# A change to a kernel

A Trainium2 kernel in raw Bass. Each change is traced through the code before it is run; then its result is given, and at the end why.

## The inputs

From the reference program:

~~~python
kernel_name = 'mk_recurrent_d1_jaxref_r8_b968c3'
_drawn_inputs = setup_inputs
def setup_inputs(seed: int=0):
    np.random.seed(seed)
    _w = jnp.asarray
    def _L0_attn_setup():
        import jax, jax.numpy as jnp
        import numpy as np
        H, P, N, DM = (32, 64, 64, 128)
        DI = H * P
        TH = H * (N // 2)
        DPROJ = 2 * DI + 2 * N + H + TH + H
        def _rms(x, w, eps=1e-05):
            return x * jax.lax.rsqrt(jnp.mean(x * x, -1, keepdims=True) + eps) * w
        key = jax.random.key(seed)
        ks = jax.random.split(key, 5)
        return {'u': jax.random.normal(ks[0], (2, 256, DM), jnp.float32), 'in_proj_w': jax.random.normal(ks[1], (DPROJ, DM), jnp.float32) * (1.0 / np.sqrt(DM)), 'dt_bias': jax.random.normal(ks[2], (H,), jnp.float32), 'A_log': jnp.log(jax.random.uniform(ks[3], (H,), jnp.float32, 1.0, 16.0)), 'D': jnp.ones((H,), jnp.float32), 'B_norm_w': jnp.ones((N,), jnp.float32), 'C_norm_w': jnp.ones((N,), jnp.float32), 'B_bias': jnp.ones((H, N), jnp.float32), 'C_bias': jnp.ones((H, N), jnp.float32), 'norm_w': jnp.ones((DI,), jnp.float32), 'out_proj_w': jax.random.normal(ks[4], (DM, DI), jnp.float32) * (1.0 / np.sqrt(DI))}
    _L0_attn_in = _L0_attn_setup()
    def _L0_ffn_setup():
        import jax, jax.numpy as jnp
        import numpy as np
        FP8_E4M3_MAX = 448.0
        def fake_quant_fp8(t):
            amax = jnp.max(jnp.abs(t))
            scale = FP8_E4M3_MAX / jnp.maximum(amax, 1e-12)
            q = (t * scale).astype(jnp.float8_e4m3fn).astype(jnp.float32)
            return q / scale
        key = jax.random.key(seed)
        k1, k2, k3 = jax.random.split(key, 3)
        d_in, d_out = (128, 128)
        x = jax.random.normal(k1, (4, 1024, d_in), dtype=jnp.float32)
        weight = jax.random.normal(k2, (d_out, d_in), dtype=jnp.float32) * (1.0 / np.sqrt(d_in))
        bias = jax.random.normal(k3, (d_out,), dtype=jnp.float32) * 0.01
        return {'x': x, 'weight': weight, 'bias': bias}
    _L0_ffn_in = _L0_ffn_setup()
    _d = {'L0_attn_u': _L0_attn_in['u'], 'L0_attn_in_proj_w': _L0_attn_in['in_proj_w'], 'L0_attn_dt_bias': _L0_attn_in['dt_bias'], 'L0_attn_A_log': _L0_attn_in['A_log'], 'L0_attn_D': _L0_attn_in['D'], 'L0_attn_B_norm_w': _L0_attn_in['B_norm_w'], 'L0_attn_C_norm_w': _L0_attn_in['C_norm_w'], 'L0_attn_B_bias': _L0_attn_in['B_bias'], 'L0_attn_C_bias': _L0_attn_in['C_bias'], 'L0_attn_norm_w': _L0_attn_in['norm_w'], 'L0_attn_out_proj_w': _L0_attn_in['out_proj_w'], 'L0_ffn_weight': _L0_ffn_in['weight'], 'L0_ffn_bias': _L0_ffn_in['bias']}
    _x0 = _d['L0_attn_u']
    _d['L0_attn_u'] = jax.random.normal(jax.random.fold_in(jax.random.key(seed), 1), (4, 1024, 128), dtype=_x0.dtype)
    del _x0
    return _d
def setup_inputs(seed=0):
    import zlib
    import numpy as np
    out = dict(_drawn_inputs(seed))
    spreads = {'L0_attn_D': (1.0, 0.6),
     'L0_attn_B_norm_w': (1.0, 0.6),
     'L0_attn_C_norm_w': (1.0, 0.6),
     'L0_attn_B_bias': (1.0, 0.6),
     'L0_attn_C_bias': (1.0, 0.6),
     'L0_attn_norm_w': (1.0, 0.2)}
    factors = {'L0_ffn_bias': 8.0}
    for name, (base, spread) in spreads.items():
        noise = np.random.default_rng([zlib.crc32(name.encode()), seed]).standard_normal(out[name].shape)
        drawn = base * np.exp(spread * noise) if base else spread * noise
        out[name] = jnp.asarray(drawn.astype(out[name].dtype))
    for name, factor in factors.items():
        out[name] = (out[name] * factor).astype(out[name].dtype)
    return out
~~~

## The kernel

This version passes the check below. Parts that the changes do not touch are left out, as marked.

~~~python
from contextlib import ExitStack
import concourse.bass as bass
from concourse import mybir
F32 = mybir.dt.float32
BF16 = mybir.dt.bfloat16
FP8 = mybir.dt.float8e4
ALU = mybir.AluOpType
ACT = mybir.ActivationFunctionType
AX = mybir.AxisListType
P = 128
H, HD, N, DM = 32, 64, 64, 128
DI = H * HD
BATCH, L = 4, 1024
TOK = BATCH * L
NC = TOK // P
CS = 4
ST = CS * P
NS = TOK // ST
NQ = H // 4
NP = H // 2
SPB = L // ST
EPS = 1e-5
PI = 3.14159274
TWO_PI = 6.283185
# ... lines 25 to 30 stand in the diff
def prepare(nc, K, dram, scratch, cum_stored):
    u, w_in, dt_bias, a_log, d_skip, b_norm, c_norm, b_bias, c_bias, norm_w, w_out, ffn_w, ffn_b = dram
    xn_d, tc_d, bc_d, cum_d = scratch
    with ExitStack() as ctx:
        def sb(name, shape, dt=F32):
            return ctx.enter_context(nc.sbuf_tensor(name, shape, dt))
        def sem(name):
            return ctx.enter_context(nc.semaphore(name))
        ps = [ctx.enter_context(nc.psum_tensor(f"a_ps{i}", [P, 512], F32)) for i in range(6)]
        ps_bf = [ctx.enter_context(nc.psum_tensor(f"a_psbf{i}", [P, 8, P], BF16)) for i in range(2)]
# ... lines 41 to 43 left out
        tcT = sb("a_tcT", [P, TOK])
# ... lines 45 to 61 left out
        wnc = sb("a_wnc", [P, 1])
# ... lines 63 to 68 stand in the diff
        consts = sem("a_consts")
# ... lines 70 to 79 left out
        pe_m = sem("a_pe_m")
# ... lines 81 to 86 stand in the diff
        ident = K["ident"]
        @block.sync
        def _(sp):
# ... lines 90 to 118 left out
            sp.wait_ge(v_m, 2)
            sp.dma_start(xn_d.rearrange("s p t -> p s t"), xnT[:].rearrange("p (s t) -> p s t", s=NS)).then_inc(stored, 16)
            sp.dma_start(tc_d.rearrange("s p t -> p s t"), tcT[:].rearrange("p (s t) -> p s t", s=NS)).then_inc(stored, 16)
            sp.wait_ge(v_m, 5)
# ... lines 123 to 130 stand in the diff
            n = [0]
            def link(ins):
                n[0] += 1
                ins.then_inc(pch, 1)
                pool.wait_ge(pch, n[0])
            link(nc.gpsimd.memset(ident[:], 0.0))
            link(nc.gpsimd.affine_select(out=ident[:], in_=ident[:], compare_op=ALU.not_equal, fill=1.0, base=0,
                                         pattern=[[-1, P]], channel_multiplier=1))
# ... lines 139 to 153 left out
            link(nc.gpsimd.affine_select(out=K["mask"][:].rearrange("p (c t) -> p c t", c=CS),
                                         in_=K["mask"][:].rearrange("p (c t) -> p c t", c=CS), compare_op=ALU.is_ge,
                                         fill=MASKED, base=0, pattern=[[0, CS], [1, P]], channel_multiplier=-1))
            link(nc.gpsimd.memset(sel[:], 0.0))
            for i in range(3):
                link(nc.gpsimd.affine_select(out=sel[:], in_=sel[:], compare_op=ALU.not_equal, fill=1.0,
                                             base=-32 * i, pattern=[[-1, H]], channel_multiplier=1))
            link(nc.gpsimd.tensor_copy(K["pick"][0:3 * H, :].rearrange("k (h d) -> k h d", d=P),
                                       bcast(sel[:].unsqueeze(2), [3 * H, H, P])))
            link(nc.gpsimd.memset(K["cols"][:, 0:1], PI / 2))
            link(nc.gpsimd.memset(K["cols"][:, 1:2], MAGIC))
            link(nc.gpsimd.memset(K["goes_on"][:], 1.0))
            for i in range(BATCH):
# ... lines 167 to 178 stand in the diff
        groups.append([stage2[:, 0:P], stage2[0:2 * H, 9 * P:10 * P], stage2[:, 10 * P:11 * P], prm[0:80, :]])
        for g in range(2):
            groups.append([stage2[:, (1 + 4 * g + i) * P:(2 + 4 * g + i) * P] for i in range(4)])
# ... lines 182 to 186 left out
        def _(pe):
# ... lines 188 to 247 left out
            for i in range(2):
                nc.tensor.matmul(ps[2 + i][:], mats[:, 0, :], s[2][:, 512 * i:512 * i + 512], start=True, stop=True)
                last = nc.tensor.matmul(ps[4 + i][:], ones[:, 0:P], s[2][:, 512 * i:512 * i + 512], start=True, stop=True)
            last.then_inc(pe_m, 1)
            pe.wait_ge(v_m, 7)
            for i in range(2):
                n = 512 - H * i
                nc.tensor.matmul(ps[i][:], mats[:, 1, :], s[1][:, 512 * i:512 * i + 512], start=True, stop=False)
                last = nc.tensor.matmul(ps[i][:, 0:n], mats[:, 2, :], s[1][:, 512 * i + H:512 * i + H + n], start=False, stop=True)
            last.then_inc(pe_m, 1)
            pe.wait_ge(v_m, 8)
            for g in range(4):
                if g >= 2:
# ... lines 261 to 266 stand in the diff
            if g < 8:
                return [copy(K["w_zx"][:, 512 * g:512 * g + 512], b[:])]
            if g == 8:
                return [copy(wbc[:], b[:, 0:P]), copy(wdl[:], b[:, P:P + 64]), copy(K["w_ffn"][:], b[:, 2 * P:3 * P]),
# ... lines 271 to 273 left out
        def _(dve):
            n = [0]
            def link(ins):
                n[0] += 1
                ins.then_inc(dch, 1)
                dve.wait_ge(dch, n[0])
# ... lines 280 to 392 left out
            link(nc.vector.tensor_scalar(K["dec"][:], s[2][:], -1.0, None, ALU.add))
            dve.sem_inc(for_act, 1)
            link(nc.vector.tensor_tensor(s[1][:], s[1][:], K["dec"][:], ALU.subtract))
            link(nc.vector.tensor_scalar(s[0][:], s[0][:], 0.0, None, ALU.max))
            link(nc.vector.tensor_scalar(s[3][:], s[3][:], 1.0, None, ALU.add))
            link(nc.vector.reciprocal(s[3][:], s[3][:]))
# ... lines 399 to 406 stand in the diff
            link(nc.vector.tensor_tensor(v3[2], v3[0], one_h(1), ALU.mult))
            dve.sem_inc(v_m, 1)
            dve.wait_ge(pe_m, 3)
# ... lines 410 to 413 left out
            link(nc.vector.tensor_tensor(v3[3], v3[3], bcast(cbb[:].unsqueeze(1), [P, NC, H]), ALU.add))
            dve.sem_inc(v_m, 1)
            dve.wait_ge(pe_m, 4)
            for i in range(2):
# ... lines 418 to 423 stand in the diff
                    q = slice(64 * j, 64 * j + 64)
                    link(nc.vector.tensor_copy(dt3[q, 16 * i:16 * i + 16, :],
                                               ps[4 + i][q, :].rearrange("p (c r j) -> p c r j", r=NP, j=2)[:, :, :, j]))
            c0 = s[0][:].rearrange("p (c h) -> p c h", h=H)
            for i in range(3):
                part = cum3[:, :, H * i:H * i + H]
                link(nc.vector.tensor_copy(part, c0))
# ... lines 431 to 440 stand in the diff
            for g in range(4):
                dve.wait_ge(pe_m, 6 + g)
                nc.vector.tensor_copy(K["cumT"][0:3 * H, 1024 * g:1024 * g + 1024],
                                      ps_bf[g % 2][0:3 * H].rearrange("p c t -> p (c t)")).then_inc(v_m, 1)
        @block.scalar
        def _(act):
            n = [0]
            def link(ins):
                n[0] += 1
                ins.then_inc(ach, 1)
                act.wait_ge(ach, n[0])
# ... lines 452 to 483 left out
            for g in range(1, 8, 2):
                act.wait_ge(w_t, NG + 20 + g + 1)
                nc.scalar.activation(tmp[:, 512 * g:512 * g + 512], ps[g % 4][:], ACT.Copy, scale=wnc[:, 0:1]).then_inc(w_a, 1)
            act.wait_ge(for_act, 3)
            link(nc.scalar.activation(rowb[:, H:2 * H], rowb[:, H:2 * H], ACT.Exp))
            link(nc.scalar.activation(s[3][:].rearrange("p (c h) -> p c h", h=H),
# ... lines 490 to 500 stand in the diff
    with ExitStack() as ctx:
        def sb(name, shape, dt=F32):
            return ctx.enter_context(nc.sbuf_tensor(name, shape, dt))
        def sem(name):
            return ctx.enter_context(nc.semaphore(name))
        def bank(name):
            return ctx.enter_context(nc.psum_tensor(name, [P, 512], F32))
        R = [bank("r0"), bank("r1")]
# ... lines 509 to 511 left out
        Yp = [bank("y0"), bank("y1")]
# ... lines 513 to 519 left out
        tri = sb("tri", [P, 3, ST])
        trig = sb("trig", [P, 2, 2, ST])
        part = sb("part", [P, 4, ST])
# ... lines 523 to 535 stand in the diff
        tc_loaded, xn_loaded, bc_loaded = sem("tc_loaded"), sem("xn_loaded"), sem("bc_loaded")
        cum_loaded = sem("cum_loaded")
        dup = [sem("dup0"), sem("dup1")]
        u_ready, bt_ready, x_ready, eb_ready = sem("u_ready"), sem("bt_ready"), sem("x_ready"), sem("eb_ready")
        st_ready, z_ready, out_ready, ssq_ready = sem("st_ready"), sem("z_ready"), sem("out_ready"), sem("ssq_ready")
        d_ready, s_ready, y_ready = sem("d_ready"), sem("s_ready"), sem("y_ready")
        e_ready, m_ready = sem("e_ready"), sem("m_ready")
        rounded, turned, absd = sem("rounded"), sem("turned"), sem("absd")
# ... lines 544 to 551 stand in the diff
        mags_done = sem("mags_done")
        block = ctx.enter_context(nc.Block())
        def at(per, t, k):
            return t * per + max(k, 0) + 1
        def live(t, q):
            return t * NQ + q < NS * NQ
        T1, T2, T3, T4, T8 = NQ, 2 * NQ, 3 * NQ, 4 * NQ, 8 * NQ
# ... lines 559 to 565 stand in the diff
                    sp.dma_start(bcs[64 * j:64 * j + 64, t % 2, 0:4:2, :], src).then_inc(bc_loaded, 16)
# ... lines 567 to 577 left out
                                         tri[32 * h:32 * h + 32, d:3:2 - d, :]).then_inc(dup[p], 16)
# ... lines 579 to 585 stand in the diff
            for t in range(NS):
                more = t + 1 < NS
                for q in range(NQ):
                    if q == 1 and more:
                        sp.wait_ge(part_ready, at(T8, t, 0))
# ... lines 591 to 598 left out
                    if q == NQ - 1 and more:
                        sp.wait_ge(d_ready, at(T4, t, T4))
                        load_cum(t + 1)
                    if live(t, q + 2):
# ... lines 603 to 609 stand in the diff
        @block.tensor
        def _(pe):
            for s in (u_ready, bt_ready, x_ready, eb_ready, st_ready, z_ready, out_ready, ssq_ready, d_ready, s_ready, y_ready):
                pe.sem_inc(s, 1)
# ... lines 614 to 616 left out
            def x_by_token(t, q, i):
                for c in range(2):
                    last = nc.tensor.matmul(R[i][:, 256 * c:256 * c + 256], xns[:, (t + q // NQ) % 2, (2 * i + c) * P:(2 * i + c + 1) * P],
# ... lines 620 to 629 left out
                nc.tensor.matmul(Dp[:], K["ident_bf"][:], K["mask"][:], start=True, stop=False, skip_group_check=True)
                nc.tensor.matmul(Dp[:], K["pick"][:, head * P:head * P + P], K["cumT"][:, tt * ST:tt * ST + ST],
                                 start=False, stop=True, skip_group_check=True).then_inc(d_ready, 1)
# ... lines 633 to 636 left out
                nc.tensor.matmul(Dp[:], K["pick"][0:3 * H, first:first + P],
                                 K["cumT"][0:3 * H, t * ST:t * ST + ST], start=True, stop=True).then_inc(eb_ready, 1)
# ... lines 639 to 648 left out
            def project(t, q, chunks):
                if q == 0 and chunks[0] == 0:
                    pe.wait_ge(acc_done, at(1, t, 0))
                    nc.tensor.matmul(Op[:], K["zeros_bf"][:], K["mask"][:], start=True, stop=False, skip_group_check=True)
                pe.wait_ge(yt_ready, at(T2, t, 2 * q + 2))
                for c in chunks:
                    k = slice(c * P, c * P + P)
                    for p in range(2):
                        last = nc.tensor.matmul(Op[:, k], yT[:, p, k], K["w_o"][:, (2 * q + p) * P:(2 * q + p + 1) * P],
# ... lines 658 to 666 left out
            pe.wait_ge(turned, at(T1, 0, 2))
            for i in range(2):
# ... lines 669 to 677 stand in the diff
            for t in range(NS):
                for q in range(NQ):
                    par = q % 2
                    tn = t if q < NQ - 1 else t + 1
# ... lines 682 to 686 left out
                    if q == 0:
                        pe.wait_ge(ssq_taken, at(1, t, 0))
                    pe.wait_ge(bw_ready, at(T2, t, 2 * q + 2))
                    for c in range(CS):
                        for p in range(2):
# ... lines 692 to 698 stand in the diff
                    scores(t, q, 1)
                    exponents(t, q, t, 3)
                    if live(t, q + 1):
# ... lines 702 to 710 left out
                    pe.wait_ge(hch, at(9 * NQ, t, 9 * q + 9))
                    if live(t, q + 1):
                        x_by_token(t, q + 1, 1)
                    if q > 0:
# ... lines 715 to 727 stand in the diff
                        for c in range(CS):
# ... lines 729 to 735 stand in the diff
                            for j in range(2):
                                rows = slice(64 * j, 64 * j + 64)
                                last = nc.tensor.matmul(Yp[p][rows, k], hs[rows, c, p, :], ce[rows, p, k],
# ... lines 739 to 742 left out
                    pe.wait_ge(rot_ready, at(T4, t, 4 * q + 8))
                    for p in range(2):
# ... lines 745 to 751 stand in the diff
                project(t, NQ - 1, range(CS))
                pe.wait_ge(sqa_ready, at(T2, t, T2))
                pe.wait_ge(e_ready, at(T4, t, T4 + 2 if live(t, NQ) else T4))
                for c in range(CS):
                    last = nc.tensor.matmul(Dp[:, c:c + 1], sqa[:, c * P:c * P + P], K["ones"][:, 0:1],
                                            start=True, stop=True)
# ... lines 758 to 780 stand in the diff
                if w == 0 and f == 0:
                    dve.wait_ge(dup[p], t * (DUP * NQ) + DUP * (q + 1))
                    if q % NQ == 0 and p == 0:
                        dve.wait_ge(bc_loaded, (t + (q // NQ + 1)) * BC_LOADS)
# ... lines 785 to 797 left out
            def scores(t, q, h):
                dve.wait_ge(e_ready, at(T4, t, 4 * q + h + 1))
                dve.wait_ge(s_ready, at(T4, t, 4 * q + h + 1))
                dve.wait_ge(y_ready, at(T2, t, 2 * q - 1 + h // 2))
# ... lines 802 to 809 stand in the diff
                        rotation(0, 0, p, w, f)
# ... lines 811 to 813 left out
            for t in range(NS):
                def state(t, q, c):
                    dve.wait_ge(hch, at(9 * NQ, t, 9 * q + 1 + 2 * c))
                    for p in range(2):
                        dst = hs[:, c + 1, p, :] if c < CS - 1 else K["carry"][:, 2 * q + p, :]
# ... lines 819 to 821 left out
                for q in range(NQ):
# ... lines 823 to 825 left out
                    nc.vector.tensor_scalar(hs[:, 0, :, :], K["carry"][:, 2 * q:2 * q + 2, :], K["goes_on"][:, t:t + 1],
                                            None, ALU.mult).then_inc(hch, 1)
# ... lines 828 to 838 left out
                    state(t, q, 2)
# ... lines 840 to 848 stand in the diff
                        rotation(t, q + 1, 1, 0, 1)
# ... lines 850 to 864 stand in the diff
                        dve.wait_ge(xn_loaded, (t + 1) * 16)
                        for i, op in enumerate((ALU.max, ALU.min)):
                            nc.vector.tensor_reduce(K["mags"][:, t * 2 + i:t * 2 + i + 1], xns[:, t % 2, :], AX.X, op).then_inc(mags_done, 1)
                    if live(t, q + 1):
                        scores(t, q + 1, 0)
# ... lines 870 to 876 stand in the diff
                act.wait_ge(sin_ready, at(T3, t, 3 * q))
                nc.scalar.activation(rnd[:], R[0][:], ACT.Identity, bias=K["cols"][:, 1:2]).then_inc(rounded, 1)
            def sines(t, q, first=False):
                act.wait_ge(turned, at(T1, t, q + 1))
# ... lines 881 to 886 left out
                act.wait_ge(absd, at(T1, t, q + 1))
                act.wait_ge(part_ready, at(T8, t, 8 * q))
                nc.scalar.activation(tri[:, 2, :], rnd[:], ACT.Sin, scale=-TWO_PI, bias=K["cols"][:, 0:1]).then_inc(sin_ready, 1)
            def decays(t, q, h):
# ... lines 891 to 896 stand in the diff
                nc.scalar.activation(sq[:, p, :], yT[:, p, :], ACT.Square).then_inc(sq_ready, 1)
            rounding(0, 0)
# ... lines 899 to 904 stand in the diff
                for q in range(NQ):
                    if live(t, q + 2):
# ... lines 907 to 920 stand in the diff
                    if live(t, q + 1):
# ... lines 922 to 926 left out
                nc.scalar.copy(K["s_acc"][:, t * ST:t * ST + ST], Op[:]).then_inc(acc_done, 1)
                act.wait_ge(ssq_ready, at(1, t, 1))
# ... lines 929 to 935 stand in the diff
                    pool.wait_ge(part_ready, at(T8, t, 8 * q + 4 * p + 2 * w + 2))
# ... lines 937 to 956 stand in the diff
                        pool.wait_ge(sq_ready, at(T2, t, 2))
                        nc.gpsimd.tensor_tensor(sqa[:], sq[:, 0, :], sq[:, 1, :], ALU.add).then_inc(sqa_ready, 1)
                        pool.wait_ge(sqa_ready, at(T2, t, 1))
                        pool.sem_inc(sqa_ready, 1)
# ... lines 961 to 965 left out
def finish(nc, K, u, xn_d, out):
    with ExitStack() as ctx:
        def sb(name, shape, dt=F32):
            return ctx.enter_context(nc.sbuf_tensor(name, shape, dt))
        def sem(name):
            return ctx.enter_context(nc.semaphore(name))
        ps = [ctx.enter_context(nc.psum_tensor(f"f_ps{i}", [P, 512], F32)) for i in range(2)]
# ... lines 973 to 983 left out
        th = sb("f_th", [P, 2, ST])
# ... lines 985 to 1051 left out
        def _(dve):
            n = [0]
            def link(ins):
# ... lines 1055 to 1061 stand in the diff
            link(nc.vector.tensor_tensor(mx[:, 0, :], mx[:, 0, :], mx[:, 1, :], ALU.max))
            link(nc.vector.tensor_reduce(am[:, 0:1], mx[:, 0, 0:NS], AX.X, ALU.max))
            link(nc.vector.tensor_copy(am[:, 1:2], mx[:, 0, NS:NS + 1]))
            dve.sem_inc(am_ready, 1)
# ... lines 1066 to 1077 left out
            link(nc.vector.reciprocal(r[:, 2, :], r[:, 1, :]))
            link(nc.vector.tensor_tensor(r[:, 3, :], r[:, 2, :], r[:, 2, :], ALU.mult))
# ... lines 1080 to 1086 stand in the diff
                link(nc.vector.tensor_scalar(small[:, 0:m], x, 24576.0, -24576.0, ALU.add, ALU.add))
                link(nc.vector.scalar_tensor_tensor(out=small[:, 0:m], in0=half[:, 0:m], scalar=-2.0, in1=small[:, 0:m],
                                                    op0=ALU.mult, op1=ALU.add))
# ... lines 1090 to 1121 left out
        def _(pool):
            pool.wait_ge(scales_done, 2)
            for t in range(NS + 1):
# ... lines 1125 to 1127 left out
                    nc.gpsimd.tensor_tensor(v4(sr[:, t % 2, :]), v4(K["s_acc"][:, t * ST:(t + 1) * ST]),
                                            bcast(r[:, 2, t * CS:(t + 1) * CS].unsqueeze(2), [P, CS, P]), ALU.mult).then_inc(sr_done, 1)
                if t >= 1:
# ... lines 1131 to 1134 left out
                        pool.wait_ge(stored[i], 16 * ((t - 1) // 2))
# ... lines 1136 to 1149 stand in the diff
        units(nc, K, scratch, cum_stored)
        finish(nc, K, dram[0], scratch[0], out)
NAMES = ["u", "in_proj_w", "dt_bias", "A_log", "D", "B_norm_w", "C_norm_w", "B_bias", "C_bias", "norm_w", "out_proj_w"]
def kernel(**inputs):
# ... lines 1154 to 1158 left out
    for name in ["L0_attn_" + n for n in NAMES] + ["L0_ffn_weight", "L0_ffn_bias"]:
        a = np.ascontiguousarray(inputs[name])
        arrays["in_" + name] = a
        dram.append(nc.dram_tensor("in_" + name, a.shape, mybir.dt.from_np(a.dtype), kind="ExternalInput").ap())
# ... lines 1163 to 1165 left out
~~~

## The check

Each version is built for the chip and then run in the instruction-level simulator with its race detector on. The run must end, and the outputs must be finite and agree with the reference within bounds. A version can fail by a data race, a semaphore race, a deadlock, NaN or inf, wrong values, a read of memory that it has not written, or a refusal by the build. The simulator fills memory that was never written with NaN and refuses most reads of bytes that still belong to an earlier tile.

## Change 1, to the kernel above

~~~diff
--- before.py
+++ after.py
@@ -25,6 +25,9 @@
 TURN = 0.15915494309189535
 MAGIC = 12582912.0
 MASKED = -1.0e30
+TINY = 1.0e-30
+OWN = 3 * H
+OWN_END = OWN + 2 * 3 * CS
 FP8_MAX = 448.0
 def bcast(ap, shape):
     return ap.to_broadcast(shape)
@@ -63,6 +66,10 @@
         s = [sb(f"a_s{i}", [P, NC * H]) for i in range(4)]
         dl = sb("a_dl", [P, NC * 2 * H])
         cum3 = sb("a_cum3", [P, NC, 3 * H], BF16)
+        kk = sb("a_kk", [P, NC * H])
+        lk3 = tcT[:, NC * N:NC * N + NC * 3 * H // 2].bitcast(BF16).rearrange("p (c r) -> p c r", c=NC)
+        lkT = sb("a_lkT", [3 * H, TOK], BF16)
+        own = sb("a_own", [OWN_END, ST], BF16)
         u_loaded = [sem(f"a_u_loaded{i}") for i in range(BATCH)]
         zx_loaded, rest_loaded, wo_loaded, prm_loaded = sem("a_zx"), sem("a_rest"), sem("a_wo"), sem("a_prm")
         ident_ready = sem("a_ident_ready")
@@ -81,6 +88,7 @@
         v_m = sem("a_v_m")
         for_act = sem("a_for_act")
         a_m = sem("a_a_m")
+        kk_ready, lk_cast, lk_left, lk_out, dec_exp = sem("a_kk_ready"), sem("a_lk_cast"), sem("a_lk_left"), sem("a_lk_out"), sem("a_dec_exp")
         block = ctx.enter_context(nc.Block())
         zx_nat = tmp[:].rearrange("p (a m) -> p a m", a=NC)
         wo_nat = tcT[:, 0:DI]
@@ -123,8 +131,12 @@
             sp.dma_start(bc_d.rearrange("s p t -> p s t"), tmp[:].rearrange("p (s t) -> p s t", s=NS)).then_inc(stored, 16)
             sp.wait_ge(v_m, 12)
             for i in range(3):
-                sp.dma_start(cum_d.rearrange("t c i h s -> i h (t c) s")[i],
+                sp.dma_start(cum_d[0].rearrange("t c i h s -> i h (t c) s")[i],
                              K["cumT"][H * i:H * i + H, :].rearrange("h (x s) -> h x s", s=P)).then_inc(cum_stored, 16)
+            sp.wait_ge(lk_out, 4)
+            for i in range(3):
+                sp.dma_start(cum_d[1].rearrange("t c i h s -> i h (t c) s")[i],
+                             lkT[H * i:H * i + H, :].rearrange("h (x s) -> h x s", s=P)).then_inc(cum_stored, 16)
             sp.wait_ge(stored, 48)
         @block.gpsimd
         def _(pool):
@@ -167,12 +179,25 @@
                 link(nc.gpsimd.memset(K["goes_on"][:, SPB * i:SPB * i + 1], 0.0))
             link(nc.gpsimd.memset(K["carry"][:], 0.0))
             pool.sem_inc(consts, 1)
-            own = K["cumT"][3 * H:3 * H + 3 * CS, :]
-            own4 = own.rearrange("r (t c s) -> r t c s", t=NS, c=CS)
-            link(nc.gpsimd.memset(own, -1.0))
-            for base, mult in ((0, 1), (2, -1)):
-                link(nc.gpsimd.affine_select(out=own4, in_=own4, compare_op=ALU.is_ge, fill=0.0, base=base,
-                                             pattern=[[0, NS], [-3 * mult, CS], [0, P]], channel_multiplier=mult))
+            def own_chunk(rows, first):
+                v = rows.rearrange("r (c s) -> r c s", c=CS)
+                for base, mult in ((-first, 1), (first + 2, -1)):
+                    link(nc.gpsimd.affine_select(out=v, in_=v, compare_op=ALU.is_ge, fill=0.0, base=base,
+                                                 pattern=[[-3 * mult, CS], [0, P]], channel_multiplier=mult))
+            link(nc.gpsimd.memset(own[OWN:OWN_END, :], 1.0))
+            own_chunk(own[OWN:OWN_END, :], 3 * CS)
+            link(nc.gpsimd.memset(own[OWN:OWN + 3 * CS, :], -1.0))
+            own_chunk(own[OWN:OWN + 3 * CS, :], 0)
+            link(nc.gpsimd.tensor_copy(K["cumT"][OWN:OWN_END, :].rearrange("r (t x) -> r t x", t=NS),
+                                       bcast(own[OWN:OWN_END, :].unsqueeze(1), [OWN_END - OWN, NS, ST])))
+            lk3v = lk3.rearrange("p c (i h) -> p c i h", i=3)
+            left = s[2][:].rearrange("p (c h) -> p c h", h=H)
+            for i in range(2):
+                pool.wait_ge(lk_cast, i + 1)
+                nc.gpsimd.tensor_tensor(left, left, lk3v[:, :, i, :], ALU.subtract).then_inc(lk_left, 1)
+            pool.wait_ge(dec_exp, 1)
+            pool.wait_ge(kk_ready, 1)
+            link(nc.gpsimd.tensor_tensor(K["dec"][:], K["dec"][:], kk[:], ALU.mult))
         groups = []
         for g in range(8):
             groups.append([zx_nat[:, 4 * g + i, :] for i in range(4)])
@@ -261,6 +286,15 @@
                     pe.wait_ge(v_m, 7 + g)
                 for i in range(8):
                     last = nc.tensor.transpose(ps_bf[g % 2][0:3 * H, i, :], cum3[:, 8 * g + i, :], K["ident_bf"][:])
+                last.then_inc(pe_m, 1)
+            pe.wait_ge(lk_cast, 3)
+            for g in range(4):
+                if g < 2:
+                    pe.wait_ge(v_m, 11 + g)
+                else:
+                    pe.wait_ge(lk_out, g - 1)
+                for i in range(8):
+                    last = nc.tensor.transpose(ps_bf[g % 2][0:3 * H, i, :], lk3[:, 8 * g + i, :], K["ident_bf"][:])
                 last.then_inc(pe_m, 1)
         def weight_out(g, copy):
             b = ps[g % 4]
@@ -399,8 +433,8 @@
             dve.wait_ge(a_m, 4)
             link(nc.vector.tensor_tensor(s[1][:], s[1][:], s[2][:], ALU.mult))
             link(nc.vector.tensor_tensor(s[0][:], s[0][:], s[1][:], ALU.add))
-            link(nc.vector.tensor_tensor(s[0][:], s[0][:], K["kk"][:], ALU.add))
-            link(nc.vector.tensor_tensor(K["kk"][:], s[3][:], s[0][:], ALU.mult))
+            link(nc.vector.tensor_tensor(s[0][:], s[0][:], kk[:], ALU.add))
+            link(nc.vector.tensor_tensor(kk[:], s[3][:], s[0][:], ALU.mult))
             link(nc.vector.tensor_scalar(s[1][:], s[3][:], -1.0, 1.0, ALU.mult, ALU.add))
             link(nc.vector.tensor_tensor(s[1][:], s[1][:], s[0][:], ALU.mult))
             link(nc.vector.tensor_scalar(rowb[:, H:2 * H], rowb[:, H:2 * H], -1.0, None, ALU.mult))
@@ -418,6 +452,12 @@
                 a, b = 512 * i, 512 * i + 512
                 link(nc.vector.tensor_copy(s[0][:, a:b], ps[2 + i][:]))
                 link(nc.vector.tensor_tensor(K["dec"][:, a:b], ps[4 + i][:], s[0][:, a:b], ALU.subtract))
+            dve.wait_ge(pe_m, 5)
+            for i in range(2):
+                a, b = 512 * i, 512 * i + 512
+                link(nc.vector.tensor_tensor(kk[:, a:b], kk[:, a:b], ps[i][:], ALU.add))
+            link(nc.vector.tensor_scalar(s[1][:], kk[:], TINY, None, ALU.max))
+            dve.sem_inc(kk_ready, 1)
             dt3 = K["dtot"][:].rearrange("p (c r) -> p c r", r=NP)
             for i in range(2):
                 for j in range(2):
@@ -431,10 +471,8 @@
                 if i < 2:
                     link(nc.vector.tensor_tensor(c0, c0, part, ALU.subtract))
             dve.sem_inc(v_m, 1)
-            dve.wait_ge(pe_m, 5)
             for i in range(2):
                 a, b = 512 * i, 512 * i + 512
-                link(nc.vector.tensor_tensor(K["kk"][:, a:b], K["kk"][:, a:b], ps[i][:], ALU.add))
                 link(nc.vector.tensor_tensor(s[3][:, a:b], s[3][:, a:b], ps[i][:], ALU.mult))
             cc3 = K["cc"][:].rearrange("p (c h) -> p c h", h=H)
             link(nc.vector.tensor_tensor(cc3, one_h(2), v3[3], ALU.subtract))
@@ -490,11 +528,21 @@
                                       dl[:].rearrange("p (c k) -> p c k", k=2 * H)[:, :, H:2 * H], ACT.Exp, scale=-1.0))
             nc.scalar.activation(s[1][:], s[1][:], ACT.Exp).then_inc(a_m, 1)
             act.wait_ge(for_act, 4)
-            link(nc.scalar.activation(K["kk"][:], s[2][:], ACT.Ln))
+            link(nc.scalar.activation(kk[:], s[2][:], ACT.Ln))
             act.wait_ge(for_act, 5)
-            nc.scalar.activation(s[2][:], K["kk"][:], ACT.Exp, scale=-1.0).then_inc(a_m, 1)
+            nc.scalar.activation(s[2][:], kk[:], ACT.Exp, scale=-1.0).then_inc(a_m, 1)
+            act.wait_ge(kk_ready, 1)
+            link(nc.scalar.activation(s[2][:], s[1][:], ACT.Ln))
+            for i in range(3):
+                if i > 0:
+                    act.wait_ge(lk_left, i)
+                nc.scalar.copy(lk3[:, :, H * i:H * i + H], s[2][:].rearrange("p (c h) -> p c h", h=H)).then_inc(lk_cast, 1)
+            for g in range(4):
+                act.wait_ge(pe_m, 10 + g)
+                nc.scalar.copy(lkT[:, 1024 * g:1024 * g + 1024],
+                               ps_bf[g % 2][0:3 * H].rearrange("p c t -> p (c t)")).then_inc(lk_out, 1)
             act.wait_ge(v_m, 8)
-            link(nc.scalar.activation(K["dec"][:], K["dec"][:], ACT.Exp))
+            nc.scalar.activation(K["dec"][:], K["dec"][:], ACT.Exp).then_inc(dec_exp, 1)
             link(nc.scalar.activation(K["dtot"][:], K["dtot"][:], ACT.Exp))
 def units(nc, K, scratch, cum_stored):
     xn_d, tc_d, bc_d, cum_d = scratch
@@ -523,13 +571,13 @@
         rot = sb("rot", [P, 2, 2, 2, ST])
         eb = sb("eb", [P, 2, ST])
         ce = sb("ce", [P, 2, ST])
-        xk = sb("xk", [P, 2, CS, 4 * HD])
+        xr = sb("xr", [P, 2, CS, 4 * HD])
         xc = sb("xc", [P, 2, CS, 4 * HD])
         E = sb("E", [P, 2, ST])
         M = sb("M", [P, 4, ST])
         bw = sb("bw", [P, 2, CS, P])
         hs = sb("hs", [P, CS, 2, HD])
-        th = sb("th", [P, 2, ST])
+        sz = sb("sz", [P, 2, ST])
         yT = sb("yT", [P, 2, ST])
         sq = sb("sq", [P, 2, ST])
         sqa = sb("sqa", [P, ST])
@@ -544,8 +592,8 @@
         sin_ready = sem("sin_ready")
         part_ready, rot_ready = sem("part_ready"), sem("rot_ready")
         ebs_ready, ce_ready = sem("ebs_ready"), sem("ce_ready")
-        xk_ready, bw_ready = sem("xk_ready"), sem("bw_ready")
-        th_ready, sz_ready, yt_ready, sq_ready = sem("th_ready"), sem("sz_ready"), sem("yt_ready"), sem("sq_ready")
+        xr_ready, xc_ready, bw_ready = sem("xr_ready"), sem("xc_ready"), sem("bw_ready")
+        sz_ready, yt_ready, sq_ready = sem("sz_ready"), sem("yt_ready"), sem("sq_ready")
         sqa_ready = sem("sqa_ready")
         hch = sem("hch")
         acc_done, ssq_taken = sem("acc_done"), sem("ssq_taken")
@@ -559,7 +607,9 @@
         @block.sync
         def _(sp):
             def load_cum(t):
-                sp.dma_start(K["pick"][3 * H:3 * (H + CS), :], cum_d[t].rearrange("c i h s -> (c i) (h s)")).then_inc(cum_loaded, 16)
+                for a in range(2):
+                    rows = slice(OWN + 3 * CS * a, OWN + 3 * CS * (a + 1))
+                    sp.dma_start(K["pick"][rows, :], cum_d[a, t].rearrange("c i h s -> (c i) (h s)")).then_inc(cum_loaded, 16)
             def load_bc(t):
                 src = bc_d[t].rearrange("(i n) t -> n i t", i=2)
                 for j in range(2):
@@ -579,7 +629,7 @@
             sp.dma_start(tcs[:, 0, :], tc_d[0]).then_inc(tc_loaded, 16)
             sp.dma_start(xns[:, 0, :], xn_d[0]).then_inc(xn_loaded, 16)
             load_bc(0)
-            sp.wait_ge(cum_stored, 48)
+            sp.wait_ge(cum_stored, 96)
             load_cum(0)
             spread(0, 0)
             spread(0, 1)
@@ -603,7 +653,7 @@
                         spread(t, q + 2)
             sp.wait_ge(tc_loaded, 16 * NS)
             sp.wait_ge(xn_loaded, 16 * NS)
-            sp.wait_ge(cum_loaded, 16 * NS)
+            sp.wait_ge(cum_loaded, 32 * NS)
             sp.wait_ge(bc_loaded, BC_LOADS * NS)
             for p in range(2):
                 sp.wait_ge(dup[p], DUP * NS * NQ)
@@ -669,9 +719,9 @@
                 x_by_token(0, 0, i)
             pe.wait_ge(rot_ready, at(T4, 0, 4))
             for p in range(2):
-                pe.wait_ge(xk_ready, at(T2, 0, p + 1))
+                pe.wait_ge(xr_ready, at(T2, 0, p + 1))
                 b_by_token(0, p)
-            pe.wait_ge(cum_loaded, 16)
+            pe.wait_ge(cum_loaded, 32)
             exponents(0, 0, 0, 0)
             scores(0, 0, 0)
             exponents(0, 0, 0, 1)
@@ -692,7 +742,7 @@
                             for j in range(2):
                                 last = nc.tensor.matmul(R[1][64 * j:64 * j + 64, (2 * c + p) * 64:(2 * c + p) * 64 + 64],
                                                         bw[:, p, c, 64 * j:64 * j + 64],
-                                                        xk[:, par, c, (2 * p + j) * 64:(2 * p + j) * 64 + 64],
+                                                        xr[:, par, c, (2 * p + j) * 64:(2 * p + j) * 64 + 64],
                                                         start=True, stop=True)
                     last.then_inc(st_ready, 1)
                     exponents(t, q, t, 2)
@@ -715,13 +765,14 @@
                         project(t, q - 1, (2, 3))
                     for p in range(2):
                         if live(t, q + 1):
-                            pe.wait_ge(xk_ready, at(T2, t, 2 * q + 2 + p + 1))
+                            pe.wait_ge(xr_ready, at(T2, t, 2 * q + 2 + p + 1))
                         w = K["w_zx"][:, (2 * q + p) * P:(2 * q + p + 1) * P]
                         nc.tensor.matmul(R[p][:], w, xns[:, t % 2, :], start=True, stop=True).then_inc(z_ready, 1)
                     for p in range(2):
                         pe.wait_ge(m_ready, at(T4, t, 4 * q + 2 * p + 2))
                         pe.wait_ge(ce_ready, at(T2, t, 2 * q + p + 1))
                         pe.wait_ge(yt_ready, at(T2, t, 2 * q - 1 + p))
+                        pe.wait_ge(xc_ready, at(T2, t, 2 * q + 2))
                         for c in range(CS):
                             nc.tensor.matmul(Yp[p][:, c * P:c * P + P], xc[:, par, c, 128 * p:128 * p + 128], K["ident"][:],
                                              start=c == 0, stop=False, is_transpose=True, skip_group_check=True)
@@ -729,7 +780,7 @@
                             k = slice(c * P, c * P + P)
                             for j in range(2):
                                 nc.tensor.matmul(Yp[p][64 * j:64 * j + 64, k],
-                                                 xk[:, par, c, (2 * p + j) * 64:(2 * p + j) * 64 + 64], M[:, 2 * p + j, k],
+                                                 xr[:, par, c, (2 * p + j) * 64:(2 * p + j) * 64 + 64], M[:, 2 * p + j, k],
                                                  start=False, stop=False, skip_group_check=True)
                         for c in range(CS):
                             k = slice(c * P, c * P + P)
@@ -745,7 +796,7 @@
                         pe.wait_ge(sz_ready, at(T2, t, 2 * q + p + 1))
                         b_by_token(q + 1, p)
                     if q == NQ - 1:
-                        pe.wait_ge(cum_loaded, (t + 2) * 16)
+                        pe.wait_ge(cum_loaded, (t + 2) * 32)
                     exponents(t, q + 1, tn, 0)
                     scores(t, q + 1, 0)
                     exponents(t, q + 1, tn, 1)
@@ -758,23 +809,13 @@
                 last.then_inc(ssq_ready, 1)
         @block.vector
         def _(dve):
-            for s in (turned, bw_ready, m_ready, xk_ready, hch, part_ready, sz_ready, yt_ready, mags_done):
+            for s in (turned, bw_ready, m_ready, hch, part_ready, yt_ready, mags_done):
                 dve.sem_inc(s, 1)
             def angles(t, q):
                 dve.wait_ge(rounded, at(T1, t, q + 1))
                 dve.wait_ge(sin_ready, at(T3, t, 3 * q))
                 nc.vector.scalar_tensor_tensor(out=ang[:], in0=rnd[:], scalar=MAGIC, in1=R[0][:],
                                                op0=ALU.subtract, op1=ALU.subtract).then_inc(turned, 1)
-            def x_scaled(t, q, tt, i):
-                dve.wait_ge(x_ready, at(T2, t, 2 * q + i + 1))
-                dve.wait_ge(y_ready, at(T2, t, 2 * q - 2))
-                for dst, f in ((xk, "kk"), (xc, "cc")):
-                    v = K[f][:, tt * (CS * H) + 2 * i * H:tt * (CS * H) + 2 * i * H + 2 * H].rearrange("p (c h) -> p c h", h=H)
-                    v = v[:, :, 4 * (q % NQ):4 * (q % NQ) + 4].unsqueeze(3)
-                    last = nc.vector.tensor_tensor(dst[:, q % 2, 2 * i:2 * i + 2, :].rearrange("p c (h d) -> p c h d", h=4),
-                                                   R[i][:].rearrange("p (c h d) -> p c h d", c=2, h=4),
-                                                   bcast(v, [P, 2, 4, HD]), ALU.mult)
-                last.then_inc(xk_ready, 1)
             def rotation(t, q, p, w, f):
                 pair = (q % NQ) * 2 + p
                 col = K["prmT"][:, 16 * (1 + 2 * w + f) + pair:16 * (1 + 2 * w + f) + pair + 1]
@@ -802,8 +843,6 @@
                 nc.vector.tensor_tensor(M[:, h, :], Sp[h % 2][:], E[:, h % 2, :], ALU.mult).then_inc(m_ready, 1)
             angles(0, 0)
             angles(0, 1)
-            x_scaled(0, 0, 0, 0)
-            x_scaled(0, 0, 0, 1)
             for p in range(2):
                 for w in range(2):
                     for f in range(2):
@@ -840,9 +879,6 @@
                     if live(t, q + 1):
                         rotation(t, q + 1, 0, 1, 1)
                     state(t, q, 3)
-                    if live(t, q + 1):
-                        x_scaled(t, q + 1, tn, 0)
-                        x_scaled(t, q + 1, tn, 1)
                     scores(t, q, 3)
                     if live(t, q + 1):
                         rotation(t, q + 1, 1, 0, 0)
@@ -850,15 +886,11 @@
                         rotation(t, q + 1, 1, 1, 0)
                         rotation(t, q + 1, 1, 1, 1)
                     for p in range(2):
-                        dve.wait_ge(th_ready, at(T2, t, 2 * q + p + 1))
-                        nc.vector.scalar_tensor_tensor(out=th[:, p, :], in0=th[:, p, :], scalar=1.0, in1=R[p][:],
-                                                       op0=ALU.add, op1=ALU.mult).then_inc(sz_ready, 1)
-                    for p in range(2):
                         dve.wait_ge(sz_ready, at(T2, t, 2 * q + p + 1))
                         dve.wait_ge(y_ready, at(T2, t, 2 * q + p + 1))
                         dve.wait_ge(out_ready, at(T1, t, q))
                         dve.wait_ge(sq_ready, at(T2, t, 2 * q))
-                        nc.vector.tensor_tensor(yT[:, p, :], Yp[p][:], th[:, p, :], ALU.mult).then_inc(yt_ready, 1)
+                        nc.vector.tensor_tensor(yT[:, p, :], Yp[p][:], sz[:, p, :], ALU.mult).then_inc(yt_ready, 1)
                     if live(t, q + 1):
                         b_decayed(t, q + 1, tn)
                     if q == 2:
@@ -870,7 +902,7 @@
                         scores(t, q + 1, 1)
         @block.scalar
         def _(act):
-            for s in (rounded, sin_ready, absd, e_ready, ebs_ready, th_ready, sq_ready, acc_done, ssq_taken):
+            for s in (rounded, sin_ready, absd, xr_ready, e_ready, ebs_ready, sz_ready, sq_ready, acc_done, ssq_taken):
                 act.sem_inc(s, 1)
             def rounding(t, q):
                 act.wait_ge(u_ready, at(T1, t, q + 1))
@@ -891,6 +923,10 @@
                 act.wait_ge(d_ready, at(T4, t, 4 * q + h + 1))
                 act.wait_ge(m_ready, at(T4, t, 4 * q + h - 1))
                 nc.scalar.activation(E[:, h % 2, :], Dp[:], ACT.Exp).then_inc(e_ready, 1)
+            def x_taken(t, q, i):
+                act.wait_ge(x_ready, at(T2, t, 2 * q + i + 1))
+                act.wait_ge(y_ready, at(T2, t, 2 * q - 2))
+                nc.scalar.copy(xr[:, q % 2, 2 * i:2 * i + 2, :].rearrange("p c m -> p (c m)"), R[i][:]).then_inc(xr_ready, 1)
             def squares(t, q, p):
                 act.wait_ge(yt_ready, at(T2, t, 2 * q + p + 1))
                 act.wait_ge(sqa_ready, at(T2, t, 2 * q - 1 + p))
@@ -899,6 +935,8 @@
             sines(0, 0, first=True)
             rounding(0, 1)
             sines(0, 1)
+            x_taken(0, 0, 0)
+            x_taken(0, 0, 1)
             decays(0, 0, 0)
             decays(0, 0, 1)
             for t in range(NS):
@@ -907,14 +945,18 @@
                         rounding(t, q + 2)
                     decays(t, q, 2)
                     decays(t, q, 3)
+                    if live(t, q + 1):
+                        x_taken(t, q + 1, 0)
                     for p in range(2):
                         act.wait_ge(eb_ready, at(T2, t, 2 * q + p + 1))
                         act.wait_ge(ce_ready, at(T2, t, 2 * q - 1 + p))
                         nc.scalar.activation(eb[:, p, :], Dp[:], ACT.Exp).then_inc(ebs_ready, 1)
+                    if live(t, q + 1):
+                        x_taken(t, q + 1, 1)
                     for p in range(2):
                         act.wait_ge(z_ready, at(T2, t, 2 * q + p + 1))
                         act.wait_ge(yt_ready, at(T2, t, 2 * q - 1 + p))
-                        nc.scalar.activation(th[:, p, :], R[p][:], ACT.Tanh, scale=0.5).then_inc(th_ready, 1)
+                        nc.scalar.activation(sz[:, p, :], R[p][:], ACT.Silu).then_inc(sz_ready, 1)
                     if live(t, q + 2):
                         sines(t, q + 2)
                     squares(t, q, 0)
@@ -929,7 +971,7 @@
                 nc.scalar.copy(K["ssq"][:, t * CS:t * CS + CS], Dp[:, 0:CS]).then_inc(ssq_taken, 1)
         @block.gpsimd
         def _(pool):
-            for s in (rot_ready, ce_ready, sqa_ready):
+            for s in (rot_ready, xc_ready, ce_ready, sqa_ready):
                 pool.sem_inc(s, 1)
             def sums(t, q, p):
                 for w in range(2):
@@ -937,20 +979,34 @@
                     pool.wait_ge(y_ready, at(T2, t, 2 * q - 2))
                     nc.gpsimd.tensor_tensor(rot[:, q % 2, p, w, :], part[:, 2 * w, :], part[:, 2 * w + 1, :],
                                             ALU.add).then_inc(rot_ready, 1)
-            def c_decayed(t, q):
-                for p in range(2):
-                    pool.wait_ge(ebs_ready, at(T2, t, 2 * q + p + 1))
-                    pool.wait_ge(rot_ready, at(T4, t, 4 * q + 4))
-                    pool.wait_ge(y_ready, at(T2, t, 2 * q - 1 + p))
-                    nc.gpsimd.tensor_tensor(ce[:, p, :], rot[:, q % 2, p, 1, :], eb[:, p, :], ALU.mult).then_inc(ce_ready, 1)
+            def c_decayed(t, q, p):
+                pool.wait_ge(ebs_ready, at(T2, t, 2 * q + p + 1))
+                pool.wait_ge(rot_ready, at(T4, t, 4 * q + 4))
+                pool.wait_ge(y_ready, at(T2, t, 2 * q - 1 + p))
+                nc.gpsimd.tensor_tensor(ce[:, p, :], rot[:, q % 2, p, 1, :], eb[:, p, :], ALU.mult).then_inc(ce_ready, 1)
+            def x_scaled(t, q, tt, i):
+                pool.wait_ge(xr_ready, at(T2, t, 2 * q + i + 1))
+                pool.wait_ge(y_ready, at(T2, t, 2 * q - 2))
+                v = K["cc"][:, tt * (CS * H) + 2 * i * H:tt * (CS * H) + 2 * i * H + 2 * H].rearrange("p (c h) -> p c h", h=H)
+                v = v[:, :, 4 * (q % NQ):4 * (q % NQ) + 4].unsqueeze(3)
+                nc.gpsimd.tensor_tensor(xc[:, q % 2, 2 * i:2 * i + 2, :].rearrange("p c (h d) -> p c h d", h=4),
+                                        xr[:, q % 2, 2 * i:2 * i + 2, :].rearrange("p c (h d) -> p c h d", h=4),
+                                        bcast(v, [P, 2, 4, HD]), ALU.mult).then_inc(xc_ready, 1)
+            x_scaled(0, 0, 0, 0)
+            x_scaled(0, 0, 0, 1)
             sums(0, 0, 0)
             sums(0, 0, 1)
             for t in range(NS):
                 pool.wait_ge(ssq_ready, at(1, t, 0))
                 for q in range(NQ):
+                    tn = t if q < NQ - 1 else t + 1
                     if live(t, q + 1):
                         sums(t, q + 1, 0)
-                    c_decayed(t, q)
+                        x_scaled(t, q + 1, tn, 0)
+                    c_decayed(t, q, 0)
+                    if live(t, q + 1):
+                        x_scaled(t, q + 1, tn, 1)
+                    c_decayed(t, q, 1)
                     if live(t, q + 1):
                         sums(t, q + 1, 1)
                     if q == 0:
@@ -1055,7 +1111,7 @@
                 n[0] += 1
                 ins.then_inc(chain, 1)
                 dve.wait_ge(chain, n[0])
-            link(nc.vector.tensor_scalar(r[:, 0, :], K["ssq"][:], 0.25 / DI, EPS, ALU.mult, ALU.add))
+            link(nc.vector.tensor_scalar(r[:, 0, :], K["ssq"][:], 1.0 / DI, EPS, ALU.mult, ALU.add))
             dve.sem_inc(for_act, 1)
             mx = K["mags"][:].rearrange("p (t i) -> p i t", i=2)
             link(nc.vector.tensor_scalar(mx[:, 1, :], mx[:, 1, :], -1.0, None, ALU.mult))
@@ -1080,7 +1136,7 @@
             link(nc.vector.tensor_tensor(r[:, 3, :], r[:, 3, :], r[:, 0, :], ALU.mult))
             link(nc.vector.tensor_scalar(r[:, 3, :], r[:, 3, :], -0.5, 1.5, ALU.mult, ALU.add))
             link(nc.vector.tensor_tensor(r[:, 2, :], r[:, 2, :], r[:, 3, :], ALU.mult))
-            link(nc.vector.tensor_scalar(r[:, 2, :], r[:, 2, :], 0.25, None, ALU.mult))
+            link(nc.vector.tensor_scalar(r[:, 2, :], r[:, 2, :], 0.5, None, ALU.mult))
             dve.sem_inc(scales_done, 1)
             def quantise(dst, x, mg, m):
                 link(nc.vector.tensor_scalar(half[:, 0:m], x, 0.5, None, ALU.mult, saturate=False))
@@ -1136,14 +1192,14 @@
                     nc.gpsimd.tensor_tensor(o[:, i, :], sr[:, i, :], xin[:, (t - 1) % AHEAD, :], ALU.add).then_inc(o_ready, 1)
 def program(nc, dram, out):
     scratch = [nc.dram_tensor(n, [NS, P, ST], F32, kind="Internal").ap() for n in ("xn_t", "tc_t", "bc_t")]
-    scratch.append(nc.dram_tensor("cum_parts", [NS, CS, 3, H, P], BF16, kind="Internal").ap())
+    scratch.append(nc.dram_tensor("cum_parts", [2, NS, CS, 3, H, P], BF16, kind="Internal").ap())
     with ExitStack() as ctx:
         shapes = dict(ident=[P, P], ones=[P, P], w_zx=[P, 2 * DI], w_th=[P, H * 32], w_o=[P, DI], w_ffn=[P, P], prmT=[P, 80],
-                      cols=[P, 2], goes_on=[P, NS], carry=[P, NP, HD], s_acc=[P, TOK], kk=[P, NC * H], cc=[P, NC * H],
+                      cols=[P, 2], goes_on=[P, NS], carry=[P, NP, HD], s_acc=[P, TOK], cc=[P, NC * H],
                       dec=[P, NC * H], dtot=[P, NC * NP], ssq=[P, NC], mags=[P, 2 * NS + 2], d_ffnb=[P, P])
         K = {n: ctx.enter_context(nc.sbuf_tensor("k_" + n, s, F32)) for n, s in shapes.items()}
-        for n, s in dict(ident_bf=[P, P], zeros_bf=[P, P], mask=[P, ST], pick=[3 * (H + CS), H * P],
-                          cumT=[3 * (H + CS), TOK]).items():
+        for n, s in dict(ident_bf=[P, P], zeros_bf=[P, P], mask=[P, ST], pick=[OWN_END, H * P],
+                          cumT=[OWN_END, TOK]).items():
             K[n] = ctx.enter_context(nc.sbuf_tensor("k_" + n, s, BF16))
         cum_stored = ctx.enter_context(nc.semaphore("cum_stored"))
         prepare(nc, K, dram, scratch, cum_stored)
~~~

### Trace

1. Hunks in order.
- Constants: `OWN` = 96, `OWN_END` = 120, `TINY`.
- Prepare tiles: `kk` leaves K, `lk3` is a view of `tcT`, `lkT` and `own` are new. Five semaphores are new.
- SP: `cum_d` gains a leading 2, with three more stores from `lkT`.
- Pool: own rows rebuilt, `left` subtractions, `dec *= kk`.
- PE: four more transpose groups.
- DVE: the kk sum moves earlier, and `s[1]` takes the clamped kk.
- ACT: Ln, three casts, four PSUM copies.
- Units: `xk` becomes `xr` (ACT copy), `xc` moves to Pool, `th` becomes `sz` (Silu). `cum_loaded` counts 32 per tile.
- Finish: factors 1.0/DI and 0.5. Shapes of `pick` and `cumT` are 120 rows.

2. Own rows. `own_chunk(own[96:120], 12)` keeps 1.0 where -12+r-3c >= 0 and 14-r+3c >= 0, so r = 12+3c..14+3c. Then rows 0..11 are reset to -1.0 and kept where 3c <= r <= 3c+2. The last chunk c=3 holds rows 9..11 and 21..23. The Pool `link` waits separate each pair. The copy fills `cumT[96:120]`, 24 rows starting at 96. Closed.

3. Arithmetic. `pick` rows 96..107 get `cum_d[0, t]` and 108..119 get `cum_d[1, t]`, in (c i) order. `Dp` becomes mask + cum_t - cum_s + log k_s. E then carries k, so M times unscaled `xr` equals the old product. The state path gets k through `K["dec"] *= kk`. `eb` uses rows 0:96 only and gets no k. Three bf16 parts of the logarithm keep about 24 bits. The clamp precedes Ln, so log(0) cannot arise.

4. Does moving `dve.wait_ge(pe_m, 5)` ahead deadlock? Working back from `v_m` 8 before the cum copies, `v_m` 7 is the increment just before `dve.wait_ge(pe_m, 4)`. PE needs only that 7 for `pe_m` 5, so no cycle. `s[1]` is overwritten after `pe_m` 5, which PE raises after reading it; `s[2]` was last read by PE before `pe_m` 4, and ACT writes it only after `kk_ready`. `s[3]` still multiplies `ps[i]` later, and nothing printed rewrites that bank between. Closed.

5. The cast chain. Copy 0 raises `lk_cast` to 1; Pool subtracts, `lk_left` 1; ACT copies part 1, `lk_cast` 2; Pool subtracts, `lk_left` 2; ACT copies part 2, `lk_cast` 3. Pool's second subtraction is ordered after its first through `lk_cast` 2. PE starts at `lk_cast` 3.

6. PSUM reuse in the new transposes. The cum copies raise `v_m` to 9, 10, 11, 12. Group 0 takes `ps_bf[0]` after 11 and group 1 takes `ps_bf[1]` after 12; groups 2 and 3 wait `lk_out` 1 and 2. ACT waits `pe_m` 10..13, after the cum groups' 6..9. DVE needs nothing from ACT in this stretch. SP waits `v_m` 12, then `lk_out` 4. No cycle.

7. ACT exponentiates `dec` after `v_m` 8 and raises `dec_exp`. Pool waits it and `kk_ready`, then multiplies. The printed later work in the block touches neither operand. Closed.

8. `lk3` covers `tcT` columns 2048..3583, inside 4096; 1536 fp32 words are 32*96 bf16. Is it written while `tc_d`'s store still reads `tcT`? The store is issued at `v_m` 2, and a wait on `stored` would order it. ACT's and DVE's middle lines are left out; none printed shows that wait before the first cast. Open.

9. `lkT` is local to prepare, while the block's last SP wait is `stored` 48, not `cum_stored`. Can a units tile be written over bytes still being read? SP waits `cum_stored` 96 before `load_cum(0)` and `spread(0, 0)`. PE's exponents wait `cum_loaded` 32, so E, M, `eb`, `ce`, `hs`, `sz`, `yT` follow it. Rotations wait `dup`, so `part`, `rot`, `bw` follow it too. Not covered: the first `tcs`, `xns`, `bcs`, angle tiles, `tri`. `lkT` is declared late, behind `tcT`, `tmp`, `xnT`, four `s`, `dl`, `cum3`, `kk`: at least 81,920 bytes from those, plus `stage2` of at least 5632 and unseen tiles. The overlap depends on left-out allocations. Open, not certain; later tiles are protected.

10. Units, `xr`. `x_taken` for q waits `y_ready` 2q-1, the two outputs of q-2, the last parity user. PE's outputs wait `xc_ready` 2q+3, both halves, so Pool's reads of `xr` for q-2 are covered as well. PE reads `xr` of q+1 only after `xr_ready` values taken in iteration q; quad 0 is taken in the prologue. In a middle trip q=5: ACT waits 9, PE waits `xc_ready` 13, and 1 + 12 = 13 increments exist. At the last q no new x is made, and `live` guards it.

11. R banks. z into `R[p]` waits `xr_ready`. `b_by_token` waits `sz_ready`, now raised by the ACT Silu that reads `R[p]`. `x_by_token(.., 1)` waits for all `hch` of the quad. Initial increments move with the producers: `xr_ready`, `sz_ready` on ACT, `xc_ready` on Pool. Pool reads only SBUF `xr` and K, legal since the Trainium skill's PSUM page bars GpSimd from PSUM.

12. Order cycle? Pool's `x_scaled(q+1, 1)` sits before `c_decayed(q, 1)`. It needs ACT's second `x_taken`, which follows both `eb`; `eb[1]` needs `ce_ready` 2q+1, from q-1. PE's `x_by_token(q+1, 1)` needs `hch`, whose state steps precede any wait on this quad's y. PE asks for `ce_ready` of q later. ACT's first `x_taken` needs the x matmul of half 0 ahead of the `eb` matmuls; the `live(t, q + 1)` block after `exponents(t, q, t, 3)` begins there, with its body left out.

13. Cum loads: two DMAs per tile, waits 32, (t+2)*32 and 32*NS; `load_cum(t + 1)` waits all of t's `d_ready`. `cum_stored` totals 96. Every wait is for a full total.

14. Scale. The old gate was z(1+tanh(z/2)), twice Silu; its square sum was four times, matched by 0.25/DI. Now 1/DI, and the output factor doubles from 0.25 to 0.5. Consistent. Silu is listed by the Trainium skill's ScalarE page.

15. Space: prepare grows by `lkT` 8192 and `own` 1024; `kk` only changes scope. The total cannot be formed from the printed tiles.

16. Weighing: counts, values and cycles close. The riskiest new accesses are the casts into `tcT` and the stores from `lkT`. For the second, `sp.wait_ge(cum_stored, 96)` ahead of the spreads orders most of the later tiles. A data race would be the leading failure, but the printed lines do not establish one; the forecast is a pass.

Verdict before the run: it passes the check (chance of passing: 68 in 100).

### Result

The version deadlocked.

~~~text
DeadlockException: Deadlock detected!
simulate(): machine quiescent with 10 timeline(s) still parked — deadlock:
  Core 0: DVE waits for PL, PL waits for ACT, ACT waits for DVE.
  Core 0: DVE is stuck at I-10656 (TensorScalarPtr, kernel.py:828): rot_ready (Sem155) is 1 and must be >= 2. PL I-17896 (TensorTensor, kernel.py:980) would add 1, but comes 5 instructions after I-17889, where PL is stuck; 255 more instructions would add to it.
  Core 0: PL is stuck at I-17889 (EventSemaphore, just before kernel.py:992): xr_ready (Sem158) is 1 and must be >= 2. ACT I-14804 (TensorCopy, kernel.py:929) would add 1, but comes 2 instructions after I-14801, where ACT is stuck; 127 more instructions would add to it.
  Core 0: ACT is stuck at I-14801 (Activation, kernel.py:921): part_ready (Sem154) is 5 and must be >= 9. DVE I-10656 (TensorScalarPtr, kernel.py:828) would add 1, but DVE is stuck at it; 507 more instructions would add to it.
  Core 0: SP is stuck at I-1016 (DMACopy, kernel.py:627): sin_ready (Sem153) is 6 and must be >= 7. ACT I-14801 (Activation, kernel.py:921) would add 1, but ACT is stuck at it; 186 more instructions would add to it.
  Core 0: PE is stuck at I-1724 (EventSe
~~~

## Trying a fix

The message closes a three-engine cycle in the prologue of units. DVE, in a rotation of quad 0, needs `rot_ready` 2 and sees 1; Pool's `sums(0, 0, 0)` would raise it. Pool is stopped ahead of that, at `x_scaled(0, 0, 0, 0)`, on `xr_ready` 2. ACT raises that in `x_taken(0, 0, 0)`, but stops earlier, in `sines(0, 1)`: `at(T8, 0, 8)` = 9, the initial 1 plus all eight rotations, with `part_ready` at 5. SP's `sin_ready` 7 hangs on that ACT; PE's line is cut. The new Pool prologue placed both `x_scaled` calls before the sums. The repair can free the sums from `xr_ready`. Swapping the Pool pairs does it and leaves ACT's order alone. Inside the loop, `sums(t, q + 1, 0)` already comes first, and both `x_taken` calls precede `sines(t, q + 2)`.

~~~diff
--- before.py
+++ after.py
@@ -993,8 +993,8 @@
                                         xr[:, q % 2, 2 * i:2 * i + 2, :].rearrange("p c (h d) -> p c h d", h=4),
                                         bcast(v, [P, 2, 4, HD]), ALU.mult).then_inc(xc_ready, 1)
+            sums(0, 0, 0)
+            sums(0, 0, 1)
             x_scaled(0, 0, 0, 0)
             x_scaled(0, 0, 0, 1)
-            sums(0, 0, 0)
-            sums(0, 0, 1)
             for t in range(NS):
                 pool.wait_ge(ssq_ready, at(1, t, 0))
~~~

The sums of quad 0 need only `part_ready` and the initial `y_ready`, so DVE finishes eight rotations, `sines(0, 1)` passes at 9, and both `x_taken` calls then feed `x_scaled`. PE needs `xc_ready` 3 only at its first outputs. No count or tile size changes. The remaining risk is a fault the early stop hid: a later race on `xr` or a PSUM bank, a left-out wait in the loop, or values. The loop's printed orders close, so a pass is likelier. Chance of passing: 80 in 100.

The patched version passed the check.

The pass confirms that this cycle was the only fault the check reports: it ran to the end without a reported race and with values in bounds, though not on a chip. The patch cures it by exchanging two pairs of calls and drops no wait. Pool can now scale quad 0's x only after both `sums`. ACT's prologue is another place: `x_taken` ahead of `sines(0, 1)`.

## Why change 1 failed

The rule that decides the case is that an engine's queue is in order: a wait also holds back every later call of that engine, related or not. It comes from the code and the message.

Before the change, DVE did `x_scaled` straight from `R[i]` ahead of its rotations, Pool began with `sums`, and ACT had no x copy. A chip would hang too: the Trainium skill's page on debugging hangs names unsatisfiable semaphore waits as a cause.

The trace in hindsight. Steps 10 and 12 fell short. Step 10 said "quad 0 is taken in the prologue" and moved on, assuming that ACT could reach that call. Step 12 asked about an order cycle but followed only the loop body, where both orders are sound.

The printed lines nearly sufficed: `act.wait_ge(part_ready, at(T8, t, 8 * q))` with q = 1 asks for every rotation of quad 0, and Pool's new prologue starts with `x_scaled(0, 0, 0, 0)`. The body of `rotation` is only partly printed, but `part` has four slices against eight rotations, so reuse must wait for `sums`; the message confirms that link.

Step 16's claim that "cycles close" was therefore false. The questions left open in steps 8 and 9 concern lines that the patched version keeps; its run reported no race there.

To carry over. When work moves to another engine and adds calls before a software-pipelined loop, trace every engine's prologue in queue order separately from the loop. Check each new first wait against the calls placed ahead of its producer.
